# A change to a kernel

A Trainium2 kernel in Tile. Each change is traced through the code before it is run; then its result is given, and at the end why.

## The inputs

From the reference program:

~~~python
kernel_name = 'mk_adj_preln_d4_adj_512_17d222'
~~~

The reference program's inputs, by name, type and shape:

~~~text
x: float32 [128, 64, 512]
adj: float32 [128, 64, 64]
nodemask: float32 [128, 64]
L0_gnn_Wqk: float32 [512, 1024]
L0_gnn_Wv: float32 [512, 512]
L1_gnn_Wq_w: float32 [512, 512]
L1_gnn_Wq_b: float32 [512]
L1_gnn_Wk_w: float32 [512, 512]
L1_gnn_Wk_b: float32 [512]
L1_gnn_Wv_w: float32 [512, 512]
L1_gnn_Wv_b: float32 [512]
L2_gnn_Wq: float32 [512, 512]
L2_gnn_bq: float32 [512]
L2_gnn_Wk: float32 [512, 512]
L2_gnn_bk: float32 [512]
L2_gnn_Wv: float32 [512, 512]
L2_gnn_bv: float32 [512]
L2_gnn_Wo: float32 [512, 512]
L2_gnn_bo: float32 [512]
L3_gnn_Wv: float32 [512, 512]
L3_gnn_bv: float32 [512]
L3_gnn_aw: float32 [1024, 1]
L3_gnn_ab: float32 [1]
L3_gnn_Wk: float32 [3, 512, 512]
L3_gnn_bk: float32 [3, 512]
~~~

## The kernel

This version passes the check below. Parts that the changes do not touch are left out, as marked.

~~~python
from contextlib import ExitStack
import concourse.bass as bass
import concourse.tile as tile
from concourse import mybir
from concourse.masks import make_identity
from concourse._compat import with_exitstack
FP = mybir.dt.float32
AF = mybir.ActivationFunctionType
ALU = mybir.AluOpType
AX = mybir.AxisListType
P = 128
N = 64
D = 512
K = D // P
H = 8
TT = 2
T = TT * P
F = D // 2
EPS = 1e-5
@with_exitstack
def kernel_body(ctx: ExitStack, tc: tile.TileContext, a: dict, out: bass.AP):
    nc = tc.nc
    x_d, adj_d, adjT_d = a["x"], a["adj"], a["adjT"]
    n_tok = x_d.shape[0]
    n_blk = n_tok // T
    const = ctx.enter_context(tc.tile_pool(name="const", bufs=1))
    wpool = ctx.enter_context(tc.tile_pool(name="weights", bufs=1))
    big = ctx.enter_context(tc.tile_pool(name="big", bufs=2))
    med = ctx.enter_context(tc.tile_pool(name="med", bufs=3))
    snap = ctx.enter_context(tc.tile_pool(name="snap", bufs=2))
    small = ctx.enter_context(tc.tile_pool(name="small", bufs=3))
    ps_tr = ctx.enter_context(tc.tile_pool(name="ps_tr", bufs=2, space=bass.MemoryType.PSUM))
    ps_mm = ctx.enter_context(tc.tile_pool(name="ps_mm", bufs=4, space=bass.MemoryType.PSUM))
    ps_sc = ctx.enter_context(tc.tile_pool(name="ps_sc", bufs=2, space=bass.MemoryType.PSUM))
    def tokens(ap):
        return ap.rearrange("(t p) d -> p t d", p=P)
    def rows(b: int):
        return slice(b * T, (b + 1) * T)
    def load_x(b: int, source, stage: int):
        x = big.tile([P, TT, D], FP, tag="x", name=f"x{stage}_{b}", bufs=4)
        nc.sync.dma_start(x, tokens(source))
        return x
    def load_adjT(b: int, stage: int):
        adjT = med.tile([P, TT, N], FP, tag="adjT", name=f"adjT{stage}_{b}")
        nc.sync.dma_start(adjT, tokens(adjT_d[rows(b), :]))
        return adjT
    def load_adjq(b: int):
        adjq = med.tile([P, TT, 2, N], FP, tag="adjq", name=f"adjq_{b}")
        aq = adj_d[rows(b), :].rearrange("(t g q) j -> q t g j", g=2, q=N)
        for g in range(2):
            nc.sync.dma_start(adjq[g * N : (g + 1) * N], aq)
        return adjq
    B11, B21, B22, T1, T2, T4, T3 = range(7)
    quarters = ((B11, T3), (B21, B22))
    def slot(place: int, name: str):
        return wpool.tile([P, 7, 2, F], FP, tag=f"w{place}", name=name)
    def formed(w, engine):
        engine.tensor_tensor(w[:, T1], w[:, T3], w[:, B11], ALU.subtract)
        engine.tensor_tensor(w[:, T2], w[:, B22], w[:, T1], ALU.subtract)
        engine.tensor_tensor(w[:, T4], w[:, B21], w[:, T2], ALU.subtract)
        engine.tensor_tensor(w[:, T3], w[:, B22], w[:, T3], ALU.subtract)
    def fetched(name: str, place: int, queue):
        w = slot(place, name)
        for i in range(2):
            for j in range(2):
                queue.dma_start(
                    w[:, quarters[i][j]],
                    a[name][i * F : (i + 1) * F, j * F : (j + 1) * F].rearrange(
                        "(k p) o -> p k o", p=P
                    ),
                )
        return w
    def weight(name: str, place: int, queue):
        w = fetched(name, place, queue)
        formed(w, nc.gpsimd)
        return w
    def column(name: str):
        c = const.tile([P, K], FP, tag=name, name=name)
        nc.sync.dma_start(c, a[name])
        return c
    def row(name: str):
        r = const.tile([P, D], FP, tag=name, name=name)
        nc.sync.dma_start(r, a[name].to_broadcast([P, D]))
        return r
    def factor(ap, which: str, layer: int, queue):
        w = slot({"q": 4, "k": 5}[which], f"{which}_{layer}")
        w = w.rearrange("p s k o -> p (s k o)")[:, : K * D].rearrange("p (k o) -> p k o", k=K)
        for k in range(K):
            queue.dma_start(w[:, k, :], ap[k * P : (k + 1) * P, :])
        return w
    first = load_x(0, x_d[rows(0), :], 0), load_adjT(0, 0)
    f0 = [
        factor(a["L0_Wqk"][:, i * D : (i + 1) * D], c, 0, queue)
        for i, (c, queue) in enumerate((("q", nc.scalar), ("k", nc.sync)))
    ]
    w0v = fetched("L0_Wv", 1, nc.scalar)
    mcol = const.tile([P, n_tok // P], FP, tag="mcol", name="mcol")
    nc.sync.dma_start(mcol, a["maskcol"])
    b1q, b1k, b2q, b2k = (column(n) for n in ("L1_bq", "L1_bk", "L2_bq", "L2_bk"))
    b1v = row("L1_bv")
    ident = const.tile([P, P], FP, tag="ident", name="ident")
    make_identity(nc, ident)
    ones_bd = const.tile([P, P], FP, tag="ones_bd", name="ones_bd")
    nc.gpsimd.memset(ones_bd, 0.0)
    eye = const.tile([P, N], FP, tag="eye", name="eye")
    for g in range(2):
# ... lines 107 to 109 left out
    neghalf = const.tile([P, TT], FP, tag="neghalf", name="neghalf")
    nc.gpsimd.memset(neghalf, -0.5)
    def norm(x, name: str):
        stats = small.tile([P, TT, 6], FP, tag="stats", name=f"stats_{name}")
        mv = small.tile([P, TT, 2], FP, tag="mv", name=f"mv_{name}")
# ... lines 115 to 117 left out
        ve = small.tile([P, TT], FP, tag="ve", name=f"ve_{name}")
        nc.vector.tensor_scalar(ve, mv[:, :, 1], EPS, None, ALU.add)
        rstd = small.tile([P, TT], FP, tag="rstd", name=f"rstd_{name}")
        nc.gpsimd.tensor_tensor(rstd, ve, neghalf, ALU.pow)
        nmr = small.tile([P, TT], FP, tag="nmr", name=f"nmr_{name}")
        nc.vector.scalar_tensor_tensor(nmr, mv[:, :, 0], -1.0, rstd, ALU.mult, ALU.mult)
        hs = []
        for t in range(TT):
            h = med.tile([P, D], FP, tag="h", name=f"h_{name}_{t}", bufs=6)
# ... lines 127 to 131 left out
    def transposed(hs, name: str):
        hT = big.tile([P, K, T], FP, tag="hT", name=f"hT_{name}")
        for t, h in enumerate(hs):
            pt = ps_tr.tile([P, K, P], FP, tag="tr", name=f"tr_{name}_{t}")
            for k in range(K):
                nc.tensor.transpose(pt[:, k, :], h[:, k * P : (k + 1) * P], ident)
            ht = hT[:, :, t * P : (t + 1) * P]
            if t % 2:
                nc.scalar.copy(ht, pt)
            else:
                nc.vector.tensor_copy(ht, pt)
        return hT
    def norm_T(x, name: str):
        hs = norm(x, name)
        return hs, transposed(hs, name)
    def sums(hT, name: str, places=("S", "S")):
        A11, A12, A21, A22 = (
            hT[:, j * 2 : (j + 1) * 2, i * P : (i + 1) * P] for i in range(2) for j in range(2)
        )
        (S1, S2), (S3, S4) = (
            (s[:, 0], s[:, 1])
            for s in (
                med.tile([P, 2, 2, P], FP, tag=tag, name=f"S{i}_{name}", bufs=6 if tag == "S" else 3)
                for i, tag in enumerate(places)
            )
        )
        nc.gpsimd.tensor_tensor(S1, A21, A22, ALU.add)
        nc.gpsimd.tensor_tensor(S2, S1, A11, ALU.subtract)
        nc.gpsimd.tensor_tensor(S4, A12, S2, ALU.subtract)
        nc.gpsimd.tensor_tensor(S3, A11, A21, ALU.subtract)
        return {1: (A11, B11), 4: (A22, T4), 5: (S1, T1), 6: (S2, T2),
                2: (A12, B21), 3: (S4, B22), 7: (S3, T3)}
    class Product:
        def __init__(self, name: str, feature_major: bool = False):
            self.name, self.feature_major = name, feature_major
            ab = ps_mm.tile([P, 2, F], FP, tag="mm", name=f"ab_{name}")
            dc = ps_mm.tile([P, 2, F], FP, tag="mm", name=f"dc_{name}")
            self.a, self.b, self.d, self.c = ab[:, 0], ab[:, 1], dc[:, 0], dc[:, 1]
            self.begun = set()
        def add(self, which: int, ops, w, last: bool = True):
            dst, key = {
                1: (self.a, "a"), 2: (self.a, "a"), 6: (self.b, "a"), 7: (self.b, "a"),
                4: (self.d, "d"), 5: (self.c, "d"), 3: (self.c, "d"),
            }[which]
            left, place = ops[which]
            for k in range(2):
                if self.feature_major:
                    for m in range(2):
                        nc.tensor.matmul(
                            dst[:, m * P : (m + 1) * P],
                            w[:, place, k, m * P : (m + 1) * P], left[:, k, :],
                            start=key not in self.begun, stop=last and k == 1, skip_group_check=True,
                        )
                        self.begun.add(key)
                else:
                    nc.tensor.matmul(
                        dst, left[:, k, :], w[:, place, k, :],
                        start=key not in self.begun, stop=last and k == 1, skip_group_check=True,
                    )
                    self.begun.add(key)
        def early(self, ops, w, which, last: bool = True):
            for i in which:
                self.add(i, ops, w, last)
        def temp(self, tag):
            return snap.tile([P, F], FP, tag=tag, name=f"{tag}_{self.name}")
        def first(self, ops, w):
            self.early(ops, w, (1, 6))
            self.keep_ab()
        def second(self, ops, w, bias=None):
            self.early(ops, w, (5, 4))
            self.keep_dc(bias)
        def keep_ab(self):
            self.p1, self.u2 = self.temp("p1"), self.temp("u2")
            nc.scalar.copy(self.p1, self.a)
            nc.vector.tensor_tensor(self.u2, self.b, self.p1, ALU.add)
        def keep_dc(self, bias=None):
            self.p5, self.u3 = self.temp("p5"), self.temp("u3")
            if bias is None:
                nc.scalar.copy(self.p5, self.c)
            else:
                for m in range(2):
                    f = slice(m * P, (m + 1) * P)
                    nc.scalar.activation(
                        self.p5[:, f], self.c[:, f], AF.Identity, bias=bias[:, 2 + m : 3 + m]
                    )
        def late(self, ops, w, last: bool = True):
            for i in (2, 7, 3):
                self.add(i, ops, w, last)
        def store(self, y):
            nc.scalar.copy(y[:, 0, :F], self.a)
            nc.vector.tensor_tensor(self.u3, self.b, self.p1, ALU.add)
            nc.vector.tensor_tensor(y[:, 1, :F], self.d, self.u3, ALU.add)
            nc.vector.tensor_tensor(y[:, 0, F:], self.c, self.u2, ALU.add)
            nc.gpsimd.tensor_tensor(y[:, 1, F:], self.u3, self.p5, ALU.add)
        def store_T(self, y, bias):
            nc.vector.tensor_tensor(self.u3, self.b, self.p1, ALU.add)
            for m in range(2):
# ... lines 229 to 247 left out
            )
        def add_to(self, x):
            nc.gpsimd.tensor_tensor(x[:, 0, F:], self.u2, x[:, 0, F:], ALU.add)
            nc.gpsimd.tensor_tensor(x[:, 1, F:], self.p5, x[:, 1, F:], ALU.add)
            nc.vector.tensor_tensor(self.u3, self.b, self.p1, ALU.add)
            nc.gpsimd.tensor_tensor(x[:, 1, :F], self.u3, x[:, 1, :F], ALU.add)
            nc.vector.tensor_tensor(x[:, 0, F:], self.c, x[:, 0, F:], ALU.add)
            nc.vector.tensor_tensor(x[:, 0, :F], self.a, x[:, 0, :F], ALU.add)
            nc.vector.tensor_tensor(x[:, 1, :F], self.d, x[:, 1, :F], ALU.add)
            nc.gpsimd.tensor_tensor(x[:, 1, F:], self.u3, x[:, 1, F:], ALU.add)
    def side_by_side(*parts, between=()):
        between = iter(between)
        made = []
        for ops, w, bias, store, name in parts:
            p = Product(name, bias is not None)
            p.first(ops, w)
            if not made:
                for act in next(between, ()):
                    act()
            p.second(ops, w, bias)
            made.append(p)
        for p, (ops, w, bias, store, name) in zip(made, parts):
            for act in next(between, ()):
                act()
            p.late(ops, w)
            store(p)
        for acts in between:
            for act in acts:
                act()
    def products(uT, vT, name: str):
        ps = ps_sc.tile([P, TT, N], FP, tag="sc", name=f"sc_{name}")
        for t in range(TT):
            for k in range(K):
                for g in range(2):
                    c = slice(t * P + g * N, t * P + (g + 1) * N)
                    nc.tensor.matmul(
                        ps[g * N : (g + 1) * N, t, :], uT[:, k, c], vT[:, k, c],
                        start=(k == 0), stop=(k == K - 1), skip_group_check=True,
                    )
        return ps
    half = [slice(g * N, (g + 1) * N) for g in range(2)]
    def neighbour_sums(ps, e, us):
        for t in range(TT):
            for g in range(2):
                nc.tensor.matmul(
                    ps[t][half[g ^ t]], e[half[g], t, :], us[t][half[g]], start=True, stop=True
                )
        return [(0, slice(0, P), slice(0, P))] + [(1, half[g], half[1 - g]) for g in range(2)]
    def graph_sums(e, cols: int, name: str):
        ps = ps_sc.tile([P, cols], FP, tag="sc", name=f"sm_{name}")
        nc.tensor.matmul(ps, ones_bd, e, start=True, stop=True)
        return ps
    def reciprocals(e, name: str):
        den = graph_sums(e.rearrange("p t i -> p (t i)"), TT * N, name)
        r = small.tile([P, TT, N], FP, tag="r", name=f"r_{name}", bufs=2)
        nc.vector.reciprocal(r.rearrange("p t i -> p (t i)"), den)
        return r
    def transpose_weight(w, name: str):
        pts = [ps_mm.tile([P, K, P], FP, tag="mm", name=f"tw_{name}_{m}") for m in range(K)]
        for k in range(K):
            for m, pt in enumerate(pts):
                nc.tensor.transpose(pt[:, k, :], w[:, k, m * P : (m + 1) * P], ident)
        for m, pt in enumerate(pts):
            flat = pt.rearrange("p k i -> p (k i)")
            if m % 2:
                nc.scalar.copy(w[:, m, :], flat)
            else:
                nc.vector.tensor_copy(w[:, m, :], flat)
    def folded(aT, bT, layer: int, place: int):
        m = slot(place, f"fold{layer}")
        for i in range(K):
            pm = ps_mm.tile([P, D], FP, tag="mm", name=f"pf_{layer}_{i}")
            for k in range(K):
                nc.tensor.matmul(
                    pm, aT[:, k, i * P : (i + 1) * P], bT[:, k, :],
                    start=(k == 0), stop=(k == K - 1),
                )
            nc.scalar.copy(m[:, quarters[i // 2][0], i % 2, :], pm[:, :F])
            nc.vector.tensor_copy(m[:, quarters[i // 2][1], i % 2, :], pm[:, F:])
        return m
    def setup0():
        transpose_weight(f0[1], "k0")
        m = folded(*f0, 0, 0)
        formed(m, nc.vector)
        msc = const.tile([P, n_tok // P], FP, tag="msc", name="msc")
        nc.vector.tensor_scalar(msc, mcol, -(float(D) ** -0.5), None, ALU.mult)
        return m, msc
    def setup1():
        w1v = fetched("L1_Wv", 3, nc.sync)
        qT, kT = (factor(a[f"L1_W{c}"], c, 1, nc.sync) for c in "qk")
        for w, c in zip((qT, kT), "qk"):
            transpose_weight(w, f"{c}1")
        m = folded(kT, qT, 1, 2)
        formed(m, nc.gpsimd)
        pu = ps_sc.tile([P, K], FP, tag="sc", name="pu1")
        for i in range(K):
            for k in range(K):
                nc.tensor.matmul(
                    pu[:, i : i + 1], qT[:, k, i * P : (i + 1) * P], b1k[:, k : k + 1],
                    start=(k == 0), stop=(k == K - 1),
                )
        u = const.tile([P, K], FP, tag="u1", name="u1")
        nc.vector.tensor_copy(u, pu)
        bqr = med.tile([P, K, P], FP, tag="pT", name="bqr", bufs=3)
        nc.vector.tensor_copy(bqr, b1q.unsqueeze(2).to_broadcast([P, K, P]))
        pc = ps_mm.tile([P, D], FP, tag="mm", name="pc1")
        for k in range(K):
            nc.tensor.matmul(pc, bqr[:, k, :], kT[:, k, :], start=(k == 0), stop=(k == K - 1))
        c = const.tile([P, D], FP, tag="u30", name="c1")
        nc.scalar.copy(c, pc)
        pd = ps_sc.tile([P, 1], FP, tag="sc", name="pd1")
        for k in range(K):
            nc.tensor.matmul(
                pd, bqr[:, k, :], b1k[:, k : k + 1], start=(k == 0), stop=(k == K - 1)
            )
        d = const.tile([P, 1], FP, tag="d1", name="d1")
        nc.vector.tensor_copy(d, pd)
        formed(w1v, nc.gpsimd)
        return m, u, c, d, w1v, [weight(f"L2_W{c}", 4 + i, nc.sync) for i, c in enumerate("qk")]
    made1 = []
    def layer0_values(b: int, hT):
        ops = sums(hT, f"0_{b}")
        gv = big.tile([P, 2, TT, D], FP, tag="qk", name=f"gv_{b}")
        return ops, gv, (ops, w0v, None, lambda p: p.store(gv[:, 1]), f"v0_{b}")
    def layer0(b: int, x, adjT, hs, hT, between, ready=None):
        ops, gv, *part = ready or layer0_values(b, hT)
        am = small.tile([P, TT, N], FP, tag="am", name=f"am_{b}", bufs=2)
        nc.gpsimd.tensor_tensor(
            am,
            adjT,
            mcol[:, b * TT : (b + 1) * TT].unsqueeze(2).to_broadcast([P, TT, N]),
            ALU.mult,
        )
        pa = [ps_tr.tile([P, D], FP, tag="tr", name=f"pa_{b}_{t}") for t in range(TT)]
        aggs = [
            med.tile([P, D], FP, tag="agg", name=f"agg_{b}_{t}", bufs=2) for t in range(TT)
        ]
        for t, to, at in neighbour_sums(pa, am, hs):
            nc.scalar.copy(aggs[t][to], pa[t][at])
        side_by_side(
            (ops, m0, None, lambda p: p.store(gv[:, 0]), f"g0_{b}"), *part, between=between
        )
        w = small.tile([P, TT], FP, tag="w", name=f"w_{b}")
        for t in range(TT):
            nc.vector.scalar_tensor_tensor(
                aggs[t], gv[:, 0, t, :], msc[:, b * TT + t : b * TT + t + 1], aggs[t],
                ALU.mult, ALU.mult, accum_out=w[:, t : t + 1],
            )
        wd = small.tile([P, TT, N], FP, tag="e", name=f"wd_{b}")
        nc.vector.tensor_tensor(
            wd,
            eye.unsqueeze(1).to_broadcast([P, TT, N]),
            w.unsqueeze(2).to_broadcast([P, TT, N]),
            ALU.mult,
        )
        return x, gv, w, wd
    def layer0_end(b: int, x, gv, w, wd):
        wrow = graph_sums(wd.rearrange("p t i -> p (t i)"), TT * N, f"w_{b}")
        mn = small.tile([P, TT], FP, tag="mx0", name=f"mn0_{b}")
        nc.vector.tensor_reduce(
            mn, wrow.rearrange("p (t i) -> p t i", t=TT), AX.X, ALU.min
        )
        nc.vector.tensor_tensor(w, w, mn, ALU.subtract)
        tot = small.tile([P, TT], FP, tag="tot", name=f"tot_{b}")
        for t in range(TT):
            nc.scalar.activation(
                wd[:, t, :], wrow[:, t * N : (t + 1) * N], AF.Exp, bias=mn[:, t : t + 1],
                scale=-1.0, accum_out=tot[:, t : t + 1],
            )
        ex = small.tile([P, TT], FP, tag="ex", name=f"ex_{b}")
        nc.scalar.activation(ex, w, AF.Exp, scale=-1.0)
        att = small.tile([P, TT], FP, tag="att", name=f"att_{b}")
        nc.vector.reciprocal(att, tot)
        nc.vector.tensor_tensor(att, att, ex, ALU.mult)
        for t in range(TT):
            nc.vector.scalar_tensor_tensor(
                x[:, t, :], gv[:, 1, t, :], att[:, t : t + 1], x[:, t, :], ALU.mult, ALU.add
            )
    def layer1(b: int, x, adjT, hs, hT, between):
        if not made1:
            made1.extend(setup1())
        m1, u1, c1, d1, w1v = made1[:5]
        ops = sums(hT, f"1_{b}")
        gT = big.tile([P, K, T], FP, tag="qk", name=f"gT_{b}")
        v = big.tile([P, TT, D], FP, tag="v", name=f"v1_{b}")
        side_by_side(
            (ops, m1, u1, lambda p: p.store_T(gT, u1), f"g1_{b}"),
            (ops, w1v, None, lambda p: p.store(v), f"v1_{b}"),
            between=between,
        )
        be = small.tile([P, TT], FP, tag="be", name=f"be_{b}")
        for t in range(TT):
            hc = med.tile([P, D], FP, tag="agg", name=f"hc_{b}_{t}", bufs=2)
            nc.vector.scalar_tensor_tensor(
                hc, hs[t], 1.0, c1, ALU.mult, ALU.mult, accum_out=be[:, t : t + 1]
            )
        nc.vector.tensor_scalar(be, be, d1, None, ALU.add)
        s = products(gT, hT, f"1_{b}")
        e = small.tile([P, TT, N], FP, tag="e", name=f"e1_{b}")
        for t in range(TT):
            nc.scalar.activation(e[:, t, :], s[:, t, :], AF.Exp, bias=be[:, t : t + 1])
        nc.vector.tensor_tensor(e, e, adjT, ALU.mult)
        return v, e
    def layer1_end(b: int, x, v, e, to):
        po = [ps_sc.tile([P, D], FP, tag="sc", name=f"po1_{b}_{t}") for t in range(TT)]
        den = [ps_tr.tile([P, 1], FP, tag="tr", name=f"den1_{b}_{t}") for t in range(TT)]
        for t in range(TT):
            for g in range(2):
                nc.tensor.matmul(
                    den[t][half[g ^ t]], e[half[g], t, :], ones_bd[half[g], g * N : g * N + 1],
                    start=True, stop=True,
                )
        parts = neighbour_sums(po, e, [v[:, t, :] for t in range(TT)])
        r = small.tile([P, TT], FP, tag="r1", name=f"r1_{b}")
        for t in range(TT):
            nc.vector.reciprocal(r[:, t : t + 1], den[t])
        for t, out_at, at in parts:
            nc.vector.scalar_tensor_tensor(
                x[out_at, t, :], po[t][at], r[at, t : t + 1], x[out_at, t, :], ALU.mult, ALU.add
            )
        nc.sync.dma_start(tokens(to), x)
    hq = H // 2
    def setup2():
        bvc = const.tile([P, K], FP, tag="b2v", name="b2v")
        nc.sync.dma_start(bvc, a["L2_bv"].rearrange("o (k p) -> p (o k)", p=P))
        bo = const.tile([P, D], FP, tag="b2o", name="b2o")
        nc.sync.dma_start(bo, a["L2_bo"].to_broadcast([P, D]))
        wv, wo = fetched("L2_Wv", 0, nc.sync), fetched("L2_Wo", 1, nc.sync)
        yield bo, wv, wo
        formed(wv, nc.gpsimd)
        yield
        bvr = med.tile([P, K, P], FP, tag="pT", name="bvr2", bufs=3)
        nc.vector.tensor_copy(bvr, bvc.unsqueeze(2).to_broadcast([P, K, P]))
        pb = ps_mm.tile([P, 2, F], FP, tag="mm", name="pb2")
        for j in range(2):
            for k in range(K):
                nc.tensor.matmul(
                    pb[:, j, :], bvr[:, k, :], wo[:, quarters[k // 2][j], k % 2, :],
                    start=(k == 0), stop=(k == K - 1),
                )
        nc.vector.tensor_tensor(bo, pb.rearrange("p j f -> p (j f)"), bo, ALU.add)
        formed(wo, nc.gpsimd)
        yield
    def layer2_in(b: int, hT, between=()):
        ops = sums(hT, f"2_{b}")
        qk = big.tile([P, 2, K, T], FP, tag="qk", name=f"qk_{b}")
        side_by_side(*(
            (ops, w, bias, lambda p, i=i, bias=bias: p.store_T(qk[:, i], bias), f"{'qk'[i]}2_{b}")
            for i, (w, bias) in enumerate(zip(made1[5], (b2q, b2k)))
        ), between=between)
        return qk, ops
    def values(b: int, ops):
        p = Product(f"v2_{b}")
        p.first(ops, made2[1])
        p.second(ops, made2[1])
        yield
        p.late(ops, made2[1])
        v = big.tile([P, TT, D], FP, tag="v", name=f"v2_{b}")
        p.store(v)
        yield v
    def layer2_scores(b: int, adjq, qk):
        ss = [
            ps_sc.tile([P, TT, hq // 2, 2, N], FP, tag="sc", name=f"s2_{b}_{o}") for o in range(2)
        ]
        for t in range(TT):
            for c in range(hq):
                for g in range(2):
                    tok = slice(t * P + g * N, t * P + (g + 1) * N)
                    for par in range(2):
                        f = slice(par * N, (par + 1) * N)
                        half = par ^ (c % 2)
                        nc.tensor.matmul(
                            ss[c % 2][half * N : (half + 1) * N, t, c // 2, g, :],
                            qk[f, 0, c, tok], qk[f, 1, c, tok],
                            start=True, stop=True,
                        )
        es = []
        for o in range(2):
            e = med.tile([P, TT, hq // 2, 2, N], FP, tag="e2", name=f"e2_{b}_{o}", bufs=3)
            eh = e.rearrange("p t c g j -> p (t c g) j")
            nc.vector.tensor_tensor(
                e.rearrange("p t c g j -> p t c (g j)"),
                ss[o].rearrange("p t c g j -> p t c (g j)"),
                adjq.rearrange("p t g j -> p t (g j)")
                .unsqueeze(2)
                .to_broadcast([P, TT, hq // 2, 2 * N]),
                ALU.mult,
            )
            mx = small.tile([P, TT * hq], FP, tag="mx2", name=f"mx2_{b}_{o}")
            nc.vector.tensor_reduce(mx, eh, AX.X, ALU.max)
            nc.vector.tensor_tensor(
                eh, eh, mx.unsqueeze(2).to_broadcast([P, TT * hq, N]), ALU.subtract
            )
            nc.scalar.activation(e, e, AF.Exp, scale=0.25)
            r = small.tile([P, TT * hq], FP, tag="r2", name=f"r2_{b}_{o}")
            nc.vector.tensor_reduce(r, eh, AX.X, ALU.add)
            nc.vector.reciprocal(r, r)
            nc.gpsimd.tensor_tensor(
                eh, eh, r.unsqueeze(2).to_broadcast([P, TT * hq, N]), ALU.mult
            )
            es.append(e)
        return es
    def layer2_turned(b: int, es):
        pTs = []
        for o, e in enumerate(es):
            pt = ps_tr.tile([P, TT, hq // 2, P], FP, tag="tr", name=f"tr2_{b}_{o}")
            for t in range(TT):
                for c in range(hq // 2):
                    nc.tensor.transpose(
                        pt[:, t, c, :], e[:, t, c].rearrange("p g j -> p (g j)"), ident
                    )
            pT = med.tile([P, TT, hq // 2, P], FP, tag="pT", name=f"pT_{b}_{o}", bufs=3)
            nc.scalar.copy(pT, pt)
            pTs.append(pT)
        return pTs
    def layer2_context(b: int, v, pTs):
        pcs = [
            ps_sc.tile([P, hq, TT, N], FP, tag="sc", name=f"pc_{b}_{g}") for g in range(2)
        ]
        for o in range(2):
            for t in range(TT):
                for c in range(o, hq, 2):
                    for par in range(2):
                        f = (2 * c + par) * N
                        q = (par ^ o) * N
                        for g in range(2):
                            h = slice(g * N, (g + 1) * N)
                            nc.tensor.matmul(
                                pcs[g][par * N : (par + 1) * N, c, t, :],
                                v[h, t, f : f + N], pTs[o][h, t, c // 2, q : q + N],
                                start=True, stop=True,
                            )
        cT = big.tile([P, K, T], FP, tag="hT", name=f"cT_{b}")
        cg = cT.rearrange("p c (t g q) -> p c t g q", t=TT, g=2)
        for g in range(2):
            nc.scalar.copy(cg[:, :, :, g, :], pcs[g])
        return cT
    def out_part(b: int, x, cT):
        return sums(cT, f"c_{b}"), made2[2], None, lambda p: p.add_to(x), f"o2_{b}"
    def setup3():
        aw = const.tile([P, K, 2], FP, tag="aw", name="aw")
        nc.sync.dma_start(aw, a["L3_aw"])
        bv = const.tile([P, K], FP, tag="bv3", name="bv3")
        nc.sync.dma_start(bv, a["L3_bv"])
        ab = const.tile([P, 1], FP, tag="ab", name="ab")
        nc.sync.dma_start(ab, a["L3_ab"].to_broadcast([P, 1]))
        halves = []
        for i in range(2):
            w = big.tile([P, K // 2, D], FP, tag="v", name=f"w3vT_{i}")
            nc.sync.dma_start(
                w,
                a["L3_WvT"][i * D // 2 : (i + 1) * D // 2, :].rearrange("(k p) o -> p k o", p=P),
            )
            halves.append(w)
        us = []
        for s in range(2):
            awr = med.tile([P, K, P], FP, tag="pT", name=f"awr{s}", bufs=3)
            nc.vector.tensor_copy(awr, aw[:, :, s : s + 1].to_broadcast([P, K, P]))
            pu = ps_sc.tile([P, D], FP, tag="sc", name=f"pu{s}")
            for k in range(K):
                nc.tensor.matmul(
                    pu, awr[:, k, :], halves[k // 2][:, k % 2, :],
                    start=(k == 0), stop=(k == K - 1),
                )
            u = const.tile([P, D], FP, tag=f"u3{s}", name=f"u3{s}")
            nc.scalar.copy(u, pu)
            us.append(u)
        bvr = med.tile([P, K, P], FP, tag="pT", name="bvr", bufs=3)
        nc.vector.tensor_copy(bvr, bv.unsqueeze(2).to_broadcast([P, K, P]))
        pc = ps_sc.tile([P, 2], FP, tag="sc", name="pc3")
        for k in range(K):
            nc.tensor.matmul(pc, bvr[:, k, :], aw[:, k, :], start=(k == 0), stop=(k == K - 1))
        cc = small.tile([P, 2], FP, tag="cc", name="cc", bufs=1)
        nc.vector.tensor_copy(cc, pc)
        c3 = const.tile([P, 1], FP, tag="c3", name="c3")
        nc.vector.tensor_tensor(c3, cc[:, 0:1], cc[:, 1:2], ALU.add)
        nc.vector.tensor_tensor(c3, c3, ab, ALU.add)
        bs = const.tile([P, D], FP, tag="bs", name="bs")
        nc.sync.dma_start(bs, a["L3_bk"][0:1, :].to_broadcast([P, D]))
        for i in range(1, 3):
            bi = med.tile([P, D], FP, tag="agg", name=f"bk{i}", bufs=2)
            nc.sync.dma_start(bi, a["L3_bk"][i : i + 1, :].to_broadcast([P, D]))
            nc.gpsimd.tensor_tensor(bs, bs, bi, ALU.add)
        return us, c3, bs
    def layer3_norm(b: int, source):
        x = load_x(b, source, 3)
        adjT = load_adjT(b, 3)
        us, c3, _ = made3
        hs = norm(x, f"3_{b}")
        sij = small.tile([P, 2, TT], FP, tag="sij", name=f"sij_{b}")
        for s in range(2):
            for t in range(TT):
                hu = med.tile([P, D], FP, tag="agg", name=f"hu_{b}_{s}_{t}", bufs=2)
# ... lines 641 to 644 left out
        di = small.tile([P, TT, N], FP, tag="e", name=f"di_{b}")
# ... lines 646 to 651 left out
        sj = small.tile([P, TT], FP, tag="sj", name=f"sj_{b}")
        nc.vector.tensor_scalar(sj, sij[:, 0, :], c3, None, ALU.add)
        return x, adjT, hs, di, sj
    def layer3_in(b: int, x, adjT, hs, e, sj, made: list):
        pi = graph_sums(e.rearrange("p t i -> p (t i)"), TT * N, f"i_{b}")
        nc.vector.tensor_tensor(
            e,
            pi.rearrange("p (t i) -> p t i", t=TT),
            sj.unsqueeze(2).to_broadcast([P, TT, N]),
            ALU.add,
        )
        nc.vector.scalar_tensor_tensor(e, e, 0.2, e, ALU.mult, ALU.max)
        nc.scalar.activation(e, e, AF.Exp)
        al = small.tile([P, TT, N], FP, tag="am", name=f"al_{b}", bufs=2)
        nc.vector.tensor_tensor(al, e, adjT, ALU.mult)
        yield
        made.append((x, al, sums(transposed(hs, f"3_{b}"), f"3_{b}")))
        yield
    def layer3_head(b: int, ops, between):
        y = big.tile([P, 2, TT, D], FP, tag="qk", name=f"y12_{b}")
        side_by_side(*(
            (ops, w3[i], None, lambda p, i=i: p.store(y[:, i - 1]), f"y{i}_{b}") for i in (2, 1)
        ), between=between)
        return y
    def layer3_tail(b: int, al, ops, y):
# ... lines 677 to 679 left out
        den = [ps_tr.tile([P, 1], FP, tag="tr", name=f"den3_{b}_{t}") for t in range(TT)]
# ... lines 681 to 686 left out
        po = [ps_sc.tile([P, D], FP, tag="sc", name=f"po2_{b}_{t}") for t in range(TT)]
        parts = neighbour_sums(po, al, [y[:, 1, t, :] for t in range(TT)])
        r = small.tile([P, TT], FP, tag="r1", name=f"r3_{b}")
# ... lines 690 to 692 left out
        for t, to, at in parts:
# ... lines 694 to 697 left out
        y0 = big.tile([P, TT, D], FP, tag="v", name=f"y0_{b}")
# ... lines 699 to 709 left out
    def layer3_end(b: int, x, al, y, r, y0):
        po = [ps_sc.tile([P, D], FP, tag="sc", name=f"po3_{b}_{t}") for t in range(TT)]
        tz = [med.tile([P, D], FP, tag="pT", name=f"tz_{b}_{t}", bufs=3) for t in range(TT)]
        to, last = tokens(out[rows(b), :]), b + 1 == n_blk
        for t, out_at, at in neighbour_sums(po, al, [y[:, 0, t, :] for t in range(TT)]):
            nc.scalar.activation(tz[t][out_at], po[t][at], AF.Copy, scale=r[at, t : t + 1])
        for t in range(TT):
            nc.gpsimd.tensor_tensor(tz[t], tz[t], y0[:, t, :], ALU.add)
            nc.vector.scalar_tensor_tensor(
                x[:, t, :], tz[t], 0.0, x[:, t, :], ALU.max, ALU.add
            )
            if last:
                nc.sync.dma_start(to[:, t], x[:, t])
        if not last:
            nc.sync.dma_start(to, x)
    x1 = [tc.dram_tile([T, D], FP, name=f"x1_{b}") for b in range(n_blk)]
    x2 = [tc.dram_tile([T, D], FP, name=f"x2_{b}") for b in range(n_blk)]
    steps = [(layer, b0 + i) for b0 in range(0, n_blk, 2) for layer in (0, 1) for i in (0, 1)]
    loaded = {0: first}
    normed = {}
    def prepare(i: int):
        layer, b = steps[i]
        if b not in loaded:
            loaded[b] = load_x(b, x_d[rows(b), :], 0), load_adjT(b, 0)
        normed[i] = norm(loaded[b][0], f"{layer}_{b}")
    def turned(i: int):
        layer, b = steps[i]
        normed[i] = normed[i], transposed(normed[i], f"{layer}_{b}")
    loaded2, normed2 = {}, {}
    def prepare2(b: int):
        if b < n_blk:
            loaded2[b] = load_x(b, x1[b], 2), load_adjq(b)
            for t in range(TT):
                x = loaded2[b][0]
                nc.vector.tensor_tensor(x[:, t, :], x[:, t, :], b1v, ALU.add)
            normed2[b] = norm(x, f"2_{b}")
    def turned2(b: int):
        if b < n_blk:
            normed2[b] = transposed(normed2[b], f"2_{b}")
    prepare(0)
    transpose_weight(f0[0], "q0")
    formed(w0v, nc.vector)
    turned(0)
    *ready, part = layer0_values(0, normed[0][1])
    side_by_side(part)
    m0, msc = setup0()
    open_end = []
    for i, (layer, b) in enumerate(steps):
        between = [[], [], []]
        for n, end in open_end:
            between[n].append(end)
        if i + 1 < len(steps):
            between[0].append(lambda: prepare(i + 1))
            between[2].append(lambda: turned(i + 1))
        else:
            between[0].append(lambda: prepare2(0))
            between[2].append(lambda: turned2(0))
        if layer == 0:
            softmax = layer0(b, *loaded[b], *normed[i], between, ready)
            ready = None
            open_end = [(0, lambda b=b, softmax=softmax: layer0_end(b, *softmax))]
        else:
            attention = layer1(b, *loaded[b], *normed[i], between)
            open_end = [
                (1, lambda b=b, a=attention: layer1_end(b, loaded[b][0], *a, x1[b]))
            ]
        if i == len(steps) - 3:
            setup = setup2()
            made2 = next(setup)
    w3, made_in = {}, []
    made3 = normed3 = None
    ending = [lambda: None]
    def layer3_step(b: int, ahead: bool = True):
        x, al, ops = made_in.pop(0)
        stages = layer3_in(b + 1, *normed3, made_in) if b + 1 < n_blk else iter(())
        def begin():
            nonlocal normed3
            next(stages, None)
            if b + 2 < n_blk and ahead:
                normed3 = layer3_norm(b + 2, x2[b + 2])
        y = layer3_head(b, ops, [[begin], [ending.pop()], [lambda: next(stages, None)]])
        yield
        tail = layer3_tail(b, al, ops, y)
        next(tail)
        yield
        r_y0 = next(tail)
        ending.append(lambda: layer3_end(b, x, al, y, *r_y0))
        yield
    qk, ops = layer2_in(0, normed2[0], [[], [end for _, end in open_end]])
    next(setup)
    prepare2(1)
    *_, v = values(0, ops)
    next(setup)
    turned2(1)
    for i in (2, 1):
        w3[i] = weight(f"L3_Wk{i}", 1 + i, nc.sync)
    for b in range(n_blk):
        x, adjq = loaded2[b]
        es = layer2_scores(b, adjq, qk)
        for t in range(TT):
            nc.gpsimd.tensor_tensor(x[:, t, :], x[:, t, :], made2[0], ALU.add)
        stages = iter(())
        if b == n_blk - 2:
            stages = layer3_in(0, *normed3, made_in)
            next(stages)
        if b + 1 < n_blk:
            qk, ops = layer2_in(b + 1, normed2[b + 1])
        else:
            for _ in layer3_step(0, False):
                pass
        if b == n_blk - 2:
            w3[0] = weight("L3_Wk0", 4, nc.sync)
        pTs = layer2_turned(b, es)
        if b + 1 < n_blk:
            prepare2(b + 2)
            coming = values(b + 1, ops)
            next(coming)
        cT = layer2_context(b, v, pTs)
        part = out_part(b, x, cT)
        if b + 1 < n_blk:
            turned2(b + 2)
            v = next(coming)
        next(stages, None)
        side_by_side(part)
        nc.sync.dma_start(tokens(x2[b]), x)
        if b == n_blk - 4:
            made3 = setup3()
        if b >= n_blk - 3:
            normed3 = layer3_norm(b - n_blk + 3, x2[b - n_blk + 3])
    for b in range(1, n_blk):
        for _ in layer3_step(b):
            pass
    ending.pop()()
def _laid_out(i):
    def column(b):
        return b.reshape(K, P).T
    x = i["x"]
    g, n, d = x.shape
    return {
        "x": x.reshape(g * n, d),
        "adj": i["adj"].reshape(g * n, n),
        "adjT": i["adj"].transpose(0, 2, 1).reshape(g * n, n),
        "nodemask": i["nodemask"],
        "maskcol": i["nodemask"].reshape(g * n // P, P).T,
# ... lines 854 to 878 left out
def kernel(**inputs):
# ... lines 880 to 886 left out
    for name, v in _laid_out({k: _np.asarray(v) for k, v in inputs.items()}).items():
        v = _np.ascontiguousarray(v)
        arrays[f"in_{name}_dram"] = v
        args[name] = nc.dram_tensor(
# ... lines 891 to 893 left out
    out = nc.dram_tensor("out_0_dram", (shape[0] * shape[1], shape[2]), FP, kind="ExternalOutput").ap()
# ... lines 895 to 899 left out
~~~

## The check

Each version is built for the chip and then run in the instruction-level simulator with its race detector on. The run must end, and the outputs must be finite and agree with the reference within bounds. A version can fail by a data race, a semaphore race, a deadlock, NaN or inf, wrong values, a read of memory that it has not written, or a refusal by the build. The simulator fills memory that was never written with NaN and refuses most reads of bytes that still belong to an earlier tile. Tile gives a tile its slot at its first write; tiles of one tag take their slots in the order in which the code first writes them, while other ready work may be reordered; a deadlock over slots is found when the kernel is built.

## Change 1, to the kernel above

~~~diff
--- before.py
+++ after.py
@@ -54,11 +54,17 @@
     quarters = ((B11, T3), (B21, B22))
     def slot(place: int, name: str):
         return wpool.tile([P, 7, 2, F], FP, tag=f"w{place}", name=name)
+    sums_of_weights = ((T1, T3, B11), (T2, B22, T1), (T4, B21, T2), (T3, B22, T3))
     def formed(w, engine):
-        engine.tensor_tensor(w[:, T1], w[:, T3], w[:, B11], ALU.subtract)
-        engine.tensor_tensor(w[:, T2], w[:, B22], w[:, T1], ALU.subtract)
-        engine.tensor_tensor(w[:, T4], w[:, B21], w[:, T2], ALU.subtract)
-        engine.tensor_tensor(w[:, T3], w[:, B22], w[:, T3], ALU.subtract)
+        for to, x, y in sums_of_weights:
+            engine.tensor_tensor(w[:, to], w[:, x], w[:, y], ALU.subtract)
+    chores = []
+    def later(w):
+        chores.extend((w, s) for s in sums_of_weights)
+    def chore(n: int = 1):
+        for _ in range(min(n, len(chores))):
+            w, (to, x, y) = chores.pop(0)
+            nc.gpsimd.tensor_tensor(w[:, to], w[:, x], w[:, y], ALU.subtract)
     def fetched(name: str, place: int, queue):
         w = slot(place, name)
         for i in range(2):
@@ -93,7 +99,7 @@
         factor(a["L0_Wqk"][:, i * D : (i + 1) * D], c, 0, queue)
         for i, (c, queue) in enumerate((("q", nc.scalar), ("k", nc.sync)))
     ]
-    w0v = fetched("L0_Wv", 1, nc.scalar)
+    w0v = fetched("L0_Wv", 1, nc.sync)
     mcol = const.tile([P, n_tok // P], FP, tag="mcol", name="mcol")
     nc.sync.dma_start(mcol, a["maskcol"])
     b1q, b1k, b2q, b2k = (column(n) for n in ("L1_bq", "L1_bk", "L2_bq", "L2_bk"))
@@ -194,11 +200,14 @@
                 self.add(i, ops, w, last)
         def temp(self, tag):
             return snap.tile([P, F], FP, tag=tag, name=f"{tag}_{self.name}")
-        def first(self, ops, w):
-            self.early(ops, w, (1, 6))
-            self.keep_ab()
-        def second(self, ops, w, bias=None):
-            self.early(ops, w, (5, 4))
+        def first(self, ops, w, beside: bool = False):
+            self.early(ops, w, (1, 5) if beside else (1, 6))
+            if not beside:
+                self.keep_ab()
+        def second(self, ops, w, bias=None, beside: bool = False):
+            self.early(ops, w, (6, 4) if beside else (5, 4))
+            if beside:
+                self.keep_ab()
             self.keep_dc(bias)
         def keep_ab(self):
             self.p1, self.u2 = self.temp("p1"), self.temp("u2")
@@ -260,11 +269,11 @@
         made = []
         for ops, w, bias, store, name in parts:
             p = Product(name, bias is not None)
-            p.first(ops, w)
+            p.first(ops, w, len(parts) > 1)
             if not made:
                 for act in next(between, ()):
                     act()
-            p.second(ops, w, bias)
+            p.second(ops, w, bias, len(parts) > 1)
             made.append(p)
         for p, (ops, w, bias, store, name) in zip(made, parts):
             for act in next(between, ()):
@@ -326,15 +335,15 @@
             nc.vector.tensor_copy(m[:, quarters[i // 2][1], i % 2, :], pm[:, F:])
         return m
     def setup0():
-        transpose_weight(f0[1], "k0")
         m = folded(*f0, 0, 0)
         formed(m, nc.vector)
         msc = const.tile([P, n_tok // P], FP, tag="msc", name="msc")
         nc.vector.tensor_scalar(msc, mcol, -(float(D) ** -0.5), None, ALU.mult)
         return m, msc
     def setup1():
+        qT, kT = (factor(a[f"L1_W{c}"], c, 1, nc.sync) for c in "qk")
         w1v = fetched("L1_Wv", 3, nc.sync)
-        qT, kT = (factor(a[f"L1_W{c}"], c, 1, nc.sync) for c in "qk")
+        yield
         for w, c in zip((qT, kT), "qk"):
             transpose_weight(w, f"{c}1")
         m = folded(kT, qT, 1, 2)
@@ -363,14 +372,13 @@
         d = const.tile([P, 1], FP, tag="d1", name="d1")
         nc.vector.tensor_copy(d, pd)
         formed(w1v, nc.gpsimd)
-        return m, u, c, d, w1v, [weight(f"L2_W{c}", 4 + i, nc.sync) for i, c in enumerate("qk")]
-    made1 = []
-    def layer0_values(b: int, hT):
+        w2 = [fetched(f"L2_W{c}", 4 + i, nc.sync) for i, c in enumerate("qk")]
+        for w in w2:
+            later(w)
+        yield m, u, c, d, w1v, w2
+    def layer0(b: int, x, adjT, hs, hT, between):
         ops = sums(hT, f"0_{b}")
         gv = big.tile([P, 2, TT, D], FP, tag="qk", name=f"gv_{b}")
-        return ops, gv, (ops, w0v, None, lambda p: p.store(gv[:, 1]), f"v0_{b}")
-    def layer0(b: int, x, adjT, hs, hT, between, ready=None):
-        ops, gv, *part = ready or layer0_values(b, hT)
         am = small.tile([P, TT, N], FP, tag="am", name=f"am_{b}", bufs=2)
         nc.gpsimd.tensor_tensor(
             am,
@@ -384,9 +392,11 @@
         ]
         for t, to, at in neighbour_sums(pa, am, hs):
             nc.scalar.copy(aggs[t][to], pa[t][at])
-        side_by_side(
-            (ops, m0, None, lambda p: p.store(gv[:, 0]), f"g0_{b}"), *part, between=between
-        )
+        parts = [
+            (ops, m0, None, lambda p: p.store(gv[:, 0]), f"g0_{b}"),
+            (ops, w0v, None, lambda p: p.store(gv[:, 1]), f"v0_{b}"),
+        ]
+        side_by_side(*parts[:: 1 if b else -1], between=between)
         w = small.tile([P, TT], FP, tag="w", name=f"w_{b}")
         for t in range(TT):
             nc.vector.scalar_tensor_tensor(
@@ -424,8 +434,6 @@
                 x[:, t, :], gv[:, 1, t, :], att[:, t : t + 1], x[:, t, :], ALU.mult, ALU.add
             )
     def layer1(b: int, x, adjT, hs, hT, between):
-        if not made1:
-            made1.extend(setup1())
         m1, u1, c1, d1, w1v = made1[:5]
         ops = sums(hT, f"1_{b}")
         gT = big.tile([P, K, T], FP, tag="qk", name=f"gT_{b}")
@@ -470,24 +478,10 @@
     def setup2():
         bvc = const.tile([P, K], FP, tag="b2v", name="b2v")
         nc.sync.dma_start(bvc, a["L2_bv"].rearrange("o (k p) -> p (o k)", p=P))
-        bo = const.tile([P, D], FP, tag="b2o", name="b2o")
-        nc.sync.dma_start(bo, a["L2_bo"].to_broadcast([P, D]))
-        wv, wo = fetched("L2_Wv", 0, nc.sync), fetched("L2_Wo", 1, nc.sync)
-        yield bo, wv, wo
-        formed(wv, nc.gpsimd)
-        yield
-        bvr = med.tile([P, K, P], FP, tag="pT", name="bvr2", bufs=3)
-        nc.vector.tensor_copy(bvr, bvc.unsqueeze(2).to_broadcast([P, K, P]))
-        pb = ps_mm.tile([P, 2, F], FP, tag="mm", name="pb2")
-        for j in range(2):
-            for k in range(K):
-                nc.tensor.matmul(
-                    pb[:, j, :], bvr[:, k, :], wo[:, quarters[k // 2][j], k % 2, :],
-                    start=(k == 0), stop=(k == K - 1),
-                )
-        nc.vector.tensor_tensor(bo, pb.rearrange("p j f -> p (j f)"), bo, ALU.add)
-        formed(wo, nc.gpsimd)
-        yield
+        made = bvc, row("L2_bo"), fetched("L2_Wv", 0, nc.sync), fetched("L2_Wo", 1, nc.sync)
+        for w in made[2:]:
+            later(w)
+        return made
     def layer2_in(b: int, hT, between=()):
         ops = sums(hT, f"2_{b}")
         qk = big.tile([P, 2, K, T], FP, tag="qk", name=f"qk_{b}")
@@ -498,10 +492,10 @@
         return qk, ops
     def values(b: int, ops):
         p = Product(f"v2_{b}")
-        p.first(ops, made2[1])
-        p.second(ops, made2[1])
+        p.first(ops, made2[2])
+        p.second(ops, made2[2])
         yield
-        p.late(ops, made2[1])
+        p.late(ops, made2[2])
         v = big.tile([P, TT, D], FP, tag="v", name=f"v2_{b}")
         p.store(v)
         yield v
@@ -562,7 +556,7 @@
         return pTs
     def layer2_context(b: int, v, pTs):
         pcs = [
-            ps_sc.tile([P, hq, TT, N], FP, tag="sc", name=f"pc_{b}_{g}") for g in range(2)
+            ps_tr.tile([P, hq, TT, N], FP, tag="tr", name=f"pc_{b}_{g}") for g in range(2)
         ]
         for o in range(2):
             for t in range(TT):
@@ -579,11 +573,18 @@
                             )
         cT = big.tile([P, K, T], FP, tag="hT", name=f"cT_{b}")
         cg = cT.rearrange("p c (t g q) -> p c t g q", t=TT, g=2)
-        for g in range(2):
-            nc.scalar.copy(cg[:, :, :, g, :], pcs[g])
+        bvc = made2[0]
+        nc.vector.tensor_tensor(
+            cg[:, :, :, 0, :], pcs[0],
+            bvc.unsqueeze(2).unsqueeze(3).to_broadcast([P, K, TT, N]), ALU.add,
+        )
+        for c in range(K):
+            nc.scalar.activation(
+                cg[:, c, :, 1, :], pcs[1][:, c], AF.Identity, bias=bvc[:, c : c + 1]
+            )
         return cT
     def out_part(b: int, x, cT):
-        return sums(cT, f"c_{b}"), made2[2], None, lambda p: p.add_to(x), f"o2_{b}"
+        return sums(cT, f"c_{b}"), made2[3], None, lambda p: p.add_to(x), f"o2_{b}"
     def setup3():
         aw = const.tile([P, K, 2], FP, tag="aw", name="aw")
         nc.sync.dma_start(aw, a["L3_aw"])
@@ -748,13 +749,18 @@
             normed2[b] = transposed(normed2[b], f"2_{b}")
     prepare(0)
     transpose_weight(f0[0], "q0")
-    formed(w0v, nc.vector)
     turned(0)
-    *ready, part = layer0_values(0, normed[0][1])
-    side_by_side(part)
+    transpose_weight(f0[1], "k0")
     m0, msc = setup0()
+    formed(w0v, nc.gpsimd)
+    loaded[1] = load_x(1, x_d[rows(1), :], 0), load_adjT(1, 0)
+    setup = setup1()
+    next(setup)
     open_end = []
     for i, (layer, b) in enumerate(steps):
+        if i == 1:
+            made1 = next(setup)
+        chore()
         between = [[], [], []]
         for n, end in open_end:
             between[n].append(end)
@@ -765,8 +771,7 @@
             between[0].append(lambda: prepare2(0))
             between[2].append(lambda: turned2(0))
         if layer == 0:
-            softmax = layer0(b, *loaded[b], *normed[i], between, ready)
-            ready = None
+            softmax = layer0(b, *loaded[b], *normed[i], between)
             open_end = [(0, lambda b=b, softmax=softmax: layer0_end(b, *softmax))]
         else:
             attention = layer1(b, *loaded[b], *normed[i], between)
@@ -774,8 +779,7 @@
                 (1, lambda b=b, a=attention: layer1_end(b, loaded[b][0], *a, x1[b]))
             ]
         if i == len(steps) - 3:
-            setup = setup2()
-            made2 = next(setup)
+            made2 = setup2()
     w3, made_in = {}, []
     made3 = normed3 = None
     ending = [lambda: None]
@@ -796,18 +800,20 @@
         ending.append(lambda: layer3_end(b, x, al, y, *r_y0))
         yield
     qk, ops = layer2_in(0, normed2[0], [[], [end for _, end in open_end]])
-    next(setup)
     prepare2(1)
-    *_, v = values(0, ops)
-    next(setup)
+    coming = values(0, ops)
+    next(coming)
+    es = layer2_scores(0, loaded2[0][1], qk)
+    v = next(coming)
     turned2(1)
+    chore(4)
     for i in (2, 1):
-        w3[i] = weight(f"L3_Wk{i}", 1 + i, nc.sync)
+        w3[i] = fetched(f"L3_Wk{i}", 1 + i, nc.sync)
+        later(w3[i])
     for b in range(n_blk):
-        x, adjq = loaded2[b]
-        es = layer2_scores(b, adjq, qk)
-        for t in range(TT):
-            nc.gpsimd.tensor_tensor(x[:, t, :], x[:, t, :], made2[0], ALU.add)
+        x = loaded2[b][0]
+        for t in range(TT):
+            nc.gpsimd.tensor_tensor(x[:, t, :], x[:, t, :], made2[1], ALU.add)
         stages = iter(())
         if b == n_blk - 2:
             stages = layer3_in(0, *normed3, made_in)
@@ -815,22 +821,29 @@
         if b + 1 < n_blk:
             qk, ops = layer2_in(b + 1, normed2[b + 1])
         else:
-            for _ in layer3_step(0, False):
-                pass
+            parts = layer3_step(0, False)
+            next(parts)
         if b == n_blk - 2:
-            w3[0] = weight("L3_Wk0", 4, nc.sync)
+            w3[0] = fetched("L3_Wk0", 4, nc.sync)
+            later(w3[0])
         pTs = layer2_turned(b, es)
         if b + 1 < n_blk:
             prepare2(b + 2)
             coming = values(b + 1, ops)
             next(coming)
+            es = layer2_scores(b + 1, loaded2[b + 1][1], qk)
+        else:
+            next(parts)
         cT = layer2_context(b, v, pTs)
         part = out_part(b, x, cT)
         if b + 1 < n_blk:
+            v = next(coming)
             turned2(b + 2)
-            v = next(coming)
-        next(stages, None)
+            next(stages, None)
+        else:
+            next(parts)
         side_by_side(part)
+        chore(4 if b == n_blk - 2 else 1)
         nc.sync.dma_start(tokens(x2[b]), x)
         if b == n_blk - 4:
             made3 = setup3()
~~~

### Trace

1. The hunks, in order.
   - `formed` becomes a loop over `sums_of_weights`. `later` queues the four subtractions of a weight and `chore(n)` pops at most n of them onto gpsimd.
   - `w0v` loads on the sync queue.
   - `Product.first`/`second` gain `beside`: products 1,5 then 6,4, with `keep_ab` moved into `second`. `side_by_side` passes `len(parts) > 1`.
   - `setup0` loses the k transpose, which moves to the caller.
   - `setup1` becomes a generator and queues L2_Wq and L2_Wk (tags w4, w5) with `later`.
   - `layer0` builds both parts itself, in reversed order for b = 0.
   - `setup2` returns `bvc, row("L2_bo"), wv, wo`, with wv in w0 and wo in w1, both queued with `later`; the folding of the value bias into bo goes.
   - `values` and `out_part` take `made2[2]` and `made2[3]`.
   - `layer2_context` moves its PSUM tiles to tag tr and adds `bvc` while evacuating.
   - The step loop calls `chore()` once per trip. `layer2_scores` is issued earlier, the L3 weights are queued, and the last block splits `layer3_step`.

2. `formed` as a loop. The tuples give T1 = T3 − B11, T2 = B22 − T1, T4 = B21 − T2, T3 = B22 − T3, the removed four lines in order. T3 is overwritten last, after T1 has read it. The immediate form is equivalent.

3. `beside`, against the PSUM bits. Product 1 opens bank ab with `start` (key "a" absent), and product 5 opens bank dc on half c (key "d" absent). Product 6 then writes b without start. The Trainium skill's PSUM page says a start clears the bits of the whole 2 KiB bank, and that a write without it overwrites where the bit is clear, so b and d begin with overwrites. In the feature-major form only the first matmul (m = 0, k = 0) has start, and m = 1 finds clear bits. `keep_ab` follows 6 and precedes 7; `keep_dc` copies c after 5 and before 3. Each snapshot holds what it held before. Two products hold 2 × 2 = 4 mm slots, the pool's 4, and the `between` acts printed use sc and tr.

4. New names. `made1` is bound at `if i == 1: made1 = next(setup)`, and its first reader is `layer1` at i = 2. `setup` is bound before the loop and its first `next` stops at the bare `yield`. `made2[0]` is bvc, `made2[1]` the bo row, `made2[2]` wv, `made2[3]` wo; every changed index matches. `loaded[1]` is filled before `prepare(1)`, whose `if b not in loaded` then skips.

5. Slots of weights. Tags w4 and w5 hold f0 q and k, then the L1 factors, then L2_Wq and L2_Wk, each fetched after the previous reader in code. Tags w0 and w1 are refetched at i = len(steps) − 3, which is (0, b0+1) of the last pair, the last `layer0`. m0 and w0v have no later reader, so the slots can be given over. `fetched` writes four of the seven places only: B11, T3, B21, B22. The other three, T1, T2 and T4, now depend on chores.

6. Bias of the values. Adding bvc per feature to the context is exact where the softmax rows sum to one, and es is divided by its sum. `cg[:, :, :, 0, :]` and `pcs[0]` are both [P, K, TT, N], with K = 4 = hq. The second group's ACT bias is the [P,1] column c. VectorE takes one PSUM input and one SBUF input, and both engines may read PSUM. These operands are legal.

7. Chores for L2_Wq and L2_Wk. Question: are all eight done before `layer2_in(0, …)`? At i = 0 the queue is empty. At i = 1 `made1 = next(setup)` queues eight and `chore()` pops one. There is one pop per trip up to i = 2·n_blk − 1, so 2·n_blk − 1 pops are available. With n_blk = 8 that is 15, and the eight are gone after i = 8. With n_blk = 4 it would be 7, leaving one undone. `n_blk` is not worked out here, so this place alone stays open.

8. Chores for L2_Wv and L2_Wo. Question: is wv complete before `values(0, ops)`? `made2 = setup2()` stands at the bottom of trip i = len(steps) − 3, after that trip's `chore()`. The remaining trips are len − 2 and len − 1, one `chore()` each. Nothing between the loop and `values` pops more: `layer2_in`, `prepare2` and `values` as printed contain no `chore`, and `chore(4)` stands below `v = next(coming)`.
   - Trip len − 2, with the earlier eight drained: pops wv T1.
   - Trip len − 1: pops wv T2.
   - Left in the queue: wv T4, wv T3, and wo's four.
   If n_blk is small enough that the eight are not drained, wv gets fewer pops still. Two is the most for any size.

9. What `values(0)` reads. `next(coming)` runs `p.first(ops, made2[2])`, products (1, 6): B11 and T2, both written. It then runs `p.second(ops, made2[2])`, products (5, 4): T1 is written, but `4: (A22, T4)` makes the matmul read `w[:, T4, k, :]` of L2_Wv. No earlier instruction writes that place of this tile: DMAs filled places B11, T3, B21, B22, and gpsimd T1, T2. The writer of T4 is issued by `chore(4)`, after the read in code, so Tile orders it behind the read. The slot w0 last held fold0, whose T4 was written by `formed(m, nc.vector)`; those bytes belong to an earlier tile.

10. Same place, continued. `p.late` runs product 7 with `(S3, T3)` before T3 is replaced, so it would use the raw quarter and give wrong values as well. That comes after the T4 read. The `chore(4)` that follows completes wv for the next blocks and two of wo's sums.

11. Chores for wo, briefly. wo's T4 and T3 remain after `chore(4)`, and the L3 entries queue behind them. In block 0 `side_by_side(part)` uses `made2[3]`, again reading T4 before the `chore` that follows it. This is a second fault of the same kind, met later.

12. Remaining places. `layer2_scores(b + 1)` follows `layer2_turned(b)`, so with three e2 slots the two old tiles are released in code order. `adjq` has three slots and at most two blocks live there. The split `layer3_step` meets `layer2_context` on tag tr at the last block; `layer3_tail` is partly left out, so its yields are not judged. `norm`, `store_T`, `layer3_norm`, `_laid_out` and `kernel` are also partly left out and do not touch step 9.

13. Weighing. The T4 read of step 9 does not depend on the schedule or on n_blk, and it precedes the stale T3 of step 10 and the wo fault of step 11. The forecast is that the first `values(0)` is refused for reading bytes of L2_Wv that this tile never received and that still belong to the folded layer-0 weight.

Verdict before the run: it reads memory that it has not written, or goes out of bounds (chance of passing: 3 in 100).

### Result

The version read memory that it had not written, or went out of bounds.

~~~text
RuntimeError: Attempt to read data for sbuf tensor L2_Wv_9285 (id: 1747) accessed memory that's potentially conflicting with
  - fold0_270 (line 56, id: 29)
~~~

## Trying a fix

Steps 8 and 9 found it: `L2_Wv_9285` took the slot of `fold0_270`, and T4 was unwritten when read. A repair must finish every weight before its first reader. Draining to four before `layer2_in` also settles step 7; the L3 count before the last block is mended too.

~~~diff
--- before.py
+++ after.py
@@ -800,4 +800,5 @@
         ending.append(lambda: layer3_end(b, x, al, y, *r_y0))
         yield
+    chore(len(chores) - 4)
     qk, ops = layer2_in(0, normed2[0], [[], [end for _, end in open_end]])
     prepare2(1)
@@ -844,5 +845,5 @@
             next(parts)
         side_by_side(part)
-        chore(4 if b == n_blk - 2 else 1)
+        chore(len(chores) if b == n_blk - 2 else 1)
         nc.sync.dma_start(tokens(x2[b]), x)
         if b == n_blk - 4:
~~~

The first drain leaves only wo's four sums, which the existing `chore(4)` takes before block 0 reads wo. The second empties the queue before the last block reads any L3 weight. No tile is added, so no slot count changes. The remaining risk is a fault hidden until now in the split `layer3_step`, whose `layer3_tail` is partly left out, or wrong values in the new bias path; both look unlikely. Chance of passing: 86 in 100.

The patched version passed the check.

The run confirms the cure: L2_Wv is formed before `values` (not run on a chip). It gives up spreading: sums still queued are issued together before `layer2_in`. No run tested the second hunk alone. Before the last block the old line gave (n_blk − 2) + 4 pops for twelve L3 sums, short only if n_blk is below 10; w3[0]'s reader is likely in `layer3_tail`'s left-out lines.

## Why change 1 failed

The rule that decides is the check's: most reads of bytes that still belong to an earlier tile are refused, this matmul's read of L2_Wv among them. Tile orders a read behind the writes before it in code, and cannot wait for a subtraction issued later. Before the change `formed(wv, nc.gpsimd)` ran at a `next(setup)` above `values(0, ops)`. A chip would be harmed (not run): by the code, the matmul would take the folded weight's T4, finite but wrong.

The trace in hindsight. The forecast was right. Step 9 decided it, on step 8's count: "Two is the most for any size". The message names the pair of tiles but not the place: T4 if the earlier eight entries were drained, and T2 would be read first if they were not. The passing run does not settle step 7's doubt, since the patched version drains to four whatever n_blk is; with n_blk = 4 the entry left over would be L2_Wk's T3, loaded but raw, which no read refuses. Step 7 was wrong that its place alone stays open: whether the L3 sums are popped before the last block also turns on `n_blk`, and no step counted them. Step 11's second fault is gone as well: with L2_Wv drained first, `chore(4)` forms all four sums of L2_Wo. Step 10's raw T3 is cured likewise. Step 12 left `layer3_tail` unjudged, rightly; the patched version ran it in the same order.

To carry over. When the forming of a buffer is moved into a queue drained a few entries at a time, count the pops between its enqueue and its first reader, place by place, against the entries queued ahead.
